# Narrower diagonal band, with the PSUM banks divided again between transposes and row accumulators, and new placement of the events that empty an accumulator

A Trainium2 kernel in raw Bass, reviewed for correctness before it was run.

## The reference

~~~python
import numpy as np
import jax
import jax.numpy as jnp
def _softmax(x, axis=-1):
    return jax.nn.softmax(x, axis=axis)
def _gelu(x):
    return jax.nn.gelu(x, approximate=True)
def _silu(x):
    return jax.nn.silu(x)
def _sigmoid(x):
    return jax.nn.sigmoid(x)
def _layernorm(x, axis=-1, eps=1e-05):
    m = jnp.mean(x, axis=axis, keepdims=True)
    v = jnp.var(x, axis=axis, keepdims=True)
    return (x - m) / jnp.sqrt(v + eps)
def _scatter_add(tgt, idx, src, axis=0):
    return tgt.at[idx].add(src)
def _segment_sum(src, seg, n):
    return jax.ops.segment_sum(src, seg, n)
kernel_name = 'mk_adj_preln_d1_adj_r2_a7ce50'
def setup_inputs(seed: int=0):
    np.random.seed(seed)
    _w = jnp.asarray
    def _rec_inputs():
        import jax
        import jax.numpy as jnp
        _gk = jax.random.key(seed)
        x = -0.0005207 + 1.001 * jax.random.normal(jax.random.fold_in(_gk, 1), (8192, 128), jnp.float32)
        _w = (1.0 + jnp.arange(8192, dtype=jnp.float32)) ** (-0.5)
        _w = _w / _w.mean()
        _pij = jnp.clip(0.000488281 * _w[:, None] * _w[None, :], 0.0, 1.0)
        _a = jax.random.uniform(jax.random.fold_in(_gk, 2), (8192, 8192)) < _pij
        _a = jnp.logical_or(_a, jnp.eye(8192, dtype=bool))
        _af = _a.astype(jnp.float32)
        _af = _af * jax.random.uniform(jax.random.fold_in(_gk, 3), (8192, 8192), jnp.float32, 0.05, 1)
        adj = _af
        return (x, adj)
    x, adj = _rec_inputs()
    def _L0_gnn_setup():
        import jax, jax.numpy as jnp
        import numpy as np
        N = 4096
        D_IN = 128
        D_OUT = 128
        key = jax.random.key(seed)
        k1, k2, k3 = jax.random.split(key, 3)
        x = jax.random.normal(k1, (N, D_IN), dtype=jnp.float32)
        adj = jax.random.uniform(k2, (N, N), dtype=jnp.float32)
        W = jax.random.normal(k3, (D_OUT, D_IN), dtype=jnp.float32) * (1.0 / np.sqrt(D_IN))
        return {'x': x, 'adj': adj, 'W': W}
    _L0_gnn_all = _L0_gnn_setup()
    _L0_gnn_in = {k: v for k, v in _L0_gnn_all.items() if k in ('W',)}
    del _L0_gnn_all
    return {'x': x, 'adj': adj, 'L0_gnn_W': _L0_gnn_in['W']}
def reference(x, adj, L0_gnn_W):
    import jax
    import jax.numpy as jnp
    def _L0_gnn_ref(x, adj, W):
        import jax, jax.numpy as jnp
        import numpy as np
        N = 4096
        D_IN = 128
        D_OUT = 128
        A_hat = adj + jnp.eye(adj.shape[0], dtype=adj.dtype)
        d_inv_sqrt = jnp.sum(A_hat, axis=1) ** (-0.5)
        A_norm = d_inv_sqrt[:, None] * A_hat * d_inv_sqrt[None, :]
        support = x @ W.T
        out = A_norm @ support
        return jax.nn.relu(out)
    h = jnp.maximum(_layernorm(x, axis=-1), 0.0)
    x = x + _L0_gnn_ref(h, adj, L0_gnn_W)
    return x
_drawn_inputs = setup_inputs
def setup_inputs(seed=0):
    import zlib
    import numpy as np
    out = dict(_drawn_inputs(seed))
    spreads = {}
    factors = {}
    for name, (base, spread) in spreads.items():
        noise = np.random.default_rng([zlib.crc32(name.encode()), seed]).standard_normal(out[name].shape)
        drawn = base * np.exp(spread * noise) if base else spread * noise
        out[name] = jnp.asarray(drawn.astype(out[name].dtype))
    for name, factor in factors.items():
        out[name] = (out[name] * factor).astype(out[name].dtype)
    return out
~~~

## The kernel before

This version deadlocked:

~~~text
DeadlockException: Deadlock detected!
simulate(): machine quiescent with 22 timeline(s) still parked — deadlock:
  core 0 I-10519: parked on SemWait { wait: SyncWait { sync_type: semaphore, id: 130, ant_name: Some("h_ready"), wait_mode: sem_ge_imm, wait_value: Some(5), wait_reg: None }, receive_overhead_ns: 12 }
  core 0 I-1279: parked on SemWait { wait: SyncWait { sync_type: semaphore, id: 104, ant_name: Some("block_in4"), wait_mode: sem_ge_imm, wait_value: Some(160), wait_reg: None }, receive_overhead_ns: 35 }
  core 0 I-1281: parked on DeviceAcquire { device: Engine { engine: Pool, component: WAIT_STAGE }, role: OTHER, parts: DeviceParts { mask: 65535, mode: 0 } }
  core 0 I-1283: parked on DeviceAcquire { device: Engine { engine: Pool, component: WAIT_STAGE }, role: OTHER, parts: DeviceParts { mask: 65535, mode: 0 } }
  core 0 I-1285: parked on DeviceAcquire { device: Engine { engine: Pool, component: WAIT_STAGE }, role: OTHER, parts: DeviceParts { mask: 65535, mode: 0 } }
  core 0 I-1287: parked on DeviceAcquire { device: Engine { engine: Pool, component: WAIT_STAGE }, role: OTHER, parts: DeviceParts { mask: 65535, mode: 0 } }
  core 0 I-1289: parked on DeviceAcquire { device: Engine { engine: Pool, component: WAIT_STAGE }, role: OTHER, parts: DeviceParts { mask: 65535, mode: 0 } }
  core 0 I-2159: parked on SemWait { wait: SyncWait { sync_type: semaphore, id: 102, ant_name: Some("block_in2"), wait_mode: sem_ge_imm, wait_value: Some(48), wait_reg: None }, receive_overhead_ns: 4 }
[cut]
~~~

~~~python
import concourse.bass as bass
from concourse import mybir
from contextlib import ExitStack
F32 = mybir.dt.float32
F32R = mybir.dt.float32r
ALU = mybir.AluOpType
ACT = mybir.ActivationFunctionType
AXX = mybir.AxisListType.X
P = 128
SUB = 4
B = P * SUB
BAND = 3
SLOTS = 10
NPT = 3
NAT = 4
NACC = BAND + 1
AHEAD = 2
class Plan:
    def __init__(self, groups):
        self.groups = groups
        self.loads, self.units, events = [], [], []
        at, where, arrived = 0.0, {}, []
        def event(pos, *what):
            events.append((pos, len(events), what))
        def load(i, j, summed, used):
            arrived.append(len(self.loads) + 1.0)
            self.loads.append((i, j, summed, used))
            return len(self.loads) - 1
        def products(blocks, start, span):
            nonlocal at
            n = len(blocks) * SUB
            for q in range(n):
                i, j = blocks[q // SUB]
                m = where[i, j]
                at = max(at, start + span * q / n, arrived[m])
                event(at, "unit", len(self.units))
                self.units.append((m, i, j, q % SUB))
                if q % SUB == SUB - 1:
                    if j == min(i + BAND, groups - 1):
                        event(at + 0.01, "park", i)
        for g in range(groups):
            held = [(i, g - 1) for i in range(max(0, g - 1 - BAND), g)] if g else []
            left = [(g, j) for j in range(g)]
            far = [(g, j) for j in range(g + BAND + 1, groups)]
            near = [(g, j) for j in range(min(g + BAND, groups - 1), g - 1, -1)]
            key = {b: (len(held) + m) / (len(held) + len(left)) for m, b in enumerate(left)}
            key |= {b: (m + 0.5) / len(far) for m, b in enumerate(far)}
            for b in sorted(key, key=key.get) + near:
                where[b] = load(*b, True, b not in far)
                for s in range(SUB):
                    event(arrived[-1] + s / SUB, "sum", where[b], s)
            start = g * groups + 1.0
            for k, what in enumerate(("normalise", "turn", "turned", "project")):
                event(start + k, what, g)
            products(held + left, start + 1.2, groups - 1.2)
            event((g + 1) * groups + 1.0, "scale", g)
        g = groups
        start = g * groups + 1.0
        products([(i, g - 1) for i in range(max(0, g - 1 - BAND), g)], start + 1.2, SUB)
        done = []
        for i in range(groups - BAND - 1):
            blocks = [(i, j) for j in range(i + BAND + 1, groups)]
            for b in blocks:
                where[b] = load(*b, False, True)
            products(blocks, at, len(blocks))
            event(at + 0.01, "gather", i)
            done.append((at, i))
        rest = [i for i in range(groups - BAND - 1, groups)]
        for i in rest:
            pos = start + 8 + 2 * (i - rest[0])
            event(pos, "gather", i)
            done.append((pos, i))
        for pos, i in done:
            event(pos + 0.6, "turn out", i)
            event(pos + 1.2, "finish", i)
        self.timeline = [what for _, _, what in sorted(events)]
        self.finishes = [w[1] for w in self.timeline if w[0] == "finish"]
        last_use, first = {}, {}
        for pos, e in enumerate(self.timeline):
            m = e[1] if e[0] == "sum" else self.units[e[1]][0] if e[0] == "unit" else None
            if m is not None:
                last_use[m] = pos
        holds = [None] * SLOTS
        self.slots, self.evicted = [], []
        for n in range(len(self.loads)):
            s = min(range(SLOTS), key=lambda s: (-1, s) if holds[s] is None else (last_use[holds[s]], s))
            self.slots.append(s)
            self.evicted.append(holds[s])
            holds[s] = n
def sums_on_act(n, s):
    return s % 2 == 0
def gcn_kernel(nc, x, adj, w, out):
    N, D = x.shape
    G = N // B
    EPS = 1e-5
    plan = Plan(G)
    units, timeline = plan.units, plan.timeline
    x_v = x.rearrange("(g s p) d -> g p s d", s=SUB, p=P)
    out_v = out.rearrange("(g s p) d -> g p s d", s=SUB, p=P)
    adj_v = adj.rearrange("(g s p) c -> g p s c", s=SUB, p=P)
    ctx = ExitStack()
    with ctx:
        def sb(name, shape, dt=F32):
            return ctx.enter_context(nc.sbuf_tensor(name, shape, dt))
        def pb(name):
            return ctx.enter_context(nc.psum_tensor(name, [P, B], F32))
        def sem(name):
            return ctx.enter_context(nc.semaphore(name))
        A = [sb(f"A{r}", [P, SUB, B]) for r in range(SLOTS)]
        Ah = [sb(f"Ah{r}", [P, B], F32R) for r in range(NAT)]
        Al = [sb(f"Al{r}", [P, B], F32R) for r in range(NAT)]
        Sh = sb("Sh", [P, G, SUB, D], F32R)
        Sl = sb("Sl", [P, G, SUB, D], F32R)
        parked = sb("parked", [P, G, B])
        partial = sb("partial", [P, G, SUB, G])
        degree = sb("degree", [P, G, SUB])
        factor = sb("factor", [P, G, SUB])
        minus_half = sb("minus_half", [P, SUB])
        ident = sb("ident", [P, P])
        w_rows = sb("w_rows", [P, D])
        wT = sb("wT", [P, P])
        xg = sb("xg", [P, SUB, D])
        h = sb("h", [P, SUB, D])
        hT = sb("hT", [P, B])
        raw = sb("raw", [P, SUB, D])
        scaled = sb("scaled", [P, SUB, D])
        stats = sb("stats", [P, SUB, 6])
        moments = sb("moments", [P, SUB, 2])
        variance = sb("variance", [P, SUB])
        minus_mean = sb("minus_mean", [P, SUB])
        rstd = sb("rstd", [P, SUB])
        shift = sb("shift", [P, SUB])
        junk = sb("junk", [P, 2, B], mybir.dt.bfloat16)
        total, fin = hT, scaled
        pt = [pb(f"pt{r}") for r in range(NPT)]
        acc = [pb(f"acc{r}") for r in range(NACC)]
        aux = pb("aux")
        block_in = [sem(f"block_in{r}") for r in range(SLOTS)]
        w_in = sem("w_in")
        x_in = sem("x_in")
        stored = sem("stored")
        ident_ready = sem("ident_ready")
        consts_ready = sem("consts_ready")
        wT_made = sem("wT_made")
        wT_ready = sem("wT_ready")
        eye_added = sem("eye_added")
        transposed = sem("transposed")
        high_ready = sem("high_ready")
        low_ready = sem("low_ready")
        multiplied = sem("multiplied")
        act_summed = sem("act_summed")
        dve_summed = sem("dve_summed")
        parked_ready = sem("parked_ready")
        stats_ready = sem("stats_ready")
        moments_ready = sem("moments_ready")
        var_ready = sem("var_ready")
        rstd_ready = sem("rstd_ready")
        shift_ready = sem("shift_ready")
        h_ready = sem("h_ready")
        h_turned = sem("h_turned")
        hT_ready = sem("hT_ready")
        projected = sem("projected")
        raw_ready = sem("raw_ready")
        degree_ready = sem("degree_ready")
        factor_ready = sem("factor_ready")
        scaled_ready = sem("scaled_ready")
        sh_ready = sem("sh_ready")
        s_ready = sem("s_ready")
        total_ready = sem("total_ready")
        out_turned = sem("out_turned")
        relu_ready = sem("relu_ready")
        fin_ready = sem("fin_ready")
        act_sum_no, dve_sum_no = {}, {}
        for e in timeline:
            if e[0] == "sum":
                to = act_sum_no if sums_on_act(*e[1:]) else dve_sum_no
                to[e[1:]] = len(to) + 1
        act_sums_by, dve_sums_by, diagonal_by = {}, {}, {}
        for (n, s), k in act_sum_no.items():
            act_sums_by[n] = k
        for (n, s), k in dve_sum_no.items():
            dve_sums_by[n] = k
        group_of = [i for i, _, _, _ in plan.loads]
        last_unit = {}
        for k, (n, i, j, t) in enumerate(units):
            last_unit[n] = k
        uses = []
        for n in range(len(plan.loads)):
            m = plan.evicted[n]
            uses.append(1 if m is None else uses[m] + 1)
        parks = [e[1] for e in timeline if e[0] == "park"]
        gathers = [e[1] for e in timeline if e[0] == "gather"]
        rereads = G - BAND - 1
        def first_of_run(k):
            return k == 0 or units[k][1] != units[k - 1][1]
        opened = {}
        bank_of = []
        user, emptied, seen = [None] * NACC, [0] * NACC, 0
        open_bank = {}
        second = set()
        ends = {}
        for e in timeline:
            if e[0] == "unit":
                k = e[1]
                i = units[k][1]
                if i not in open_bank:
                    b = i % NACC
                    opened[k] = emptied[b]
                    open_bank[i] = b
                bank_of.append(open_bank[i])
                ends[i] = k
            elif e[0] == "park" or (e[0] == "gather" and e[1] < rereads):
                seen += 1
                emptied[open_bank.pop(e[1])] = seen
        bank_last = set()
        tail = {}
        for k, u in enumerate(units):
            i = u[1]
            phase = plan.loads[u[0]][2]
            tail[i, phase] = k
        bank_last = set(tail.values())
        row_end = tail
        def gather_no(m):
            return gathers.index([i for i in gathers if i < rereads][m - 1]) + 1
        def block_there(eng, n):
            eng.wait_ge(block_in[plan.slots[n]], 16 * uses[n])
        block = ctx.enter_context(nc.Block())
        @block.sync
        def _(sp):
            sp.dma_start(w_rows[:], w[:, :]).then_inc(w_in, 16)
            for n, (i, j, summed, used) in enumerate(plan.loads):
                if summed and n % G == 0:
                    g = n // G
                    if g >= 1:
                        sp.wait_ge(h_ready, g)
                    sp.dma_start(xg[:], x_v[g]).then_inc(x_in, 16)
                m = plan.evicted[n]
                if m is not None:
                    if m in act_sums_by:
                        sp.wait_ge(act_summed, act_sums_by[m])
                    if m in dve_sums_by:
                        sp.wait_ge(dve_summed, dve_sums_by[m])
                    if m in last_unit:
                        sp.wait_ge(transposed, last_unit[m] + 1)
                sp.dma_start(A[plan.slots[n]][:], adj_v[i][:, :, j * B:(j + 1) * B]).then_inc(
                    block_in[plan.slots[n]], 16)
        @block.gpsimd
        def _(pool):
            nc.gpsimd.memset(ident[:], 0.0).then_inc(consts_ready, 1)
            pool.wait_ge(consts_ready, 1)
            nc.gpsimd.affine_select(out=ident[:], in_=ident[:], compare_op=ALU.not_equal, fill=1.0, base=0,
                                    pattern=[[-1, P]], channel_multiplier=1).then_inc(ident_ready, 1)
            nc.gpsimd.memset(minus_half[:], -0.5).then_inc(consts_ready, 1)
            pool.wait_ge(ident_ready, 1)
            pool.wait_ge(consts_ready, 2)
            eyes, fins = 0, 0
            for e in timeline:
                if e[0] == "sum" and plan.loads[e[1]][0] == plan.loads[e[1]][1]:
                    n, s = e[1:]
                    block_there(pool, n)
                    tile = A[plan.slots[n]][:, s, s * P:(s + 1) * P]
                    nc.gpsimd.tensor_tensor(out=tile, in0=tile, in1=ident[:], op=ALU.add).then_inc(eye_added, 1)
                elif e[0] == "normalise":
                    g = e[1]
                    pool.wait_ge(var_ready, g + 1)
                    if g >= 1:
                        pool.wait_ge(h_ready, g)
                    nc.gpsimd.tensor_tensor(out=rstd[:], in0=variance[:], in1=minus_half[:],
                                            op=ALU.pow).then_inc(rstd_ready, 1)
                    pool.wait_ge(rstd_ready, g + 1)
                    nc.gpsimd.tensor_tensor(out=shift[:], in0=minus_mean[:], in1=rstd[:],
                                            op=ALU.mult).then_inc(shift_ready, 1)
                elif e[0] == "scale":
                    g = e[1]
                    pool.wait_ge(degree_ready, g + 1)
                    nc.gpsimd.tensor_tensor(out=factor[:, g, :], in0=degree[:, g, :], in1=minus_half[:],
                                            op=ALU.pow).then_inc(factor_ready, 1)
                    pool.wait_ge(factor_ready, g + 1)
                    pool.wait_ge(raw_ready, g + 1)
                    nc.gpsimd.tensor_tensor(out=scaled[:], in0=raw[:],
                                            in1=factor[:, g, :].unsqueeze(2).broadcast_to([P, SUB, D]),
                                            op=ALU.mult).then_inc(scaled_ready, 1)
                    pool.wait_ge(scaled_ready, g + 1)
                    nc.gpsimd.tensor_copy(Sh[:, g], scaled[:]).then_inc(sh_ready, 1)
                    pool.wait_ge(sh_ready, g + 1)
                    nc.gpsimd.tensor_tensor(out=Sl[:, g], in0=scaled[:], in1=Sh[:, g].bitcast(F32),
                                            op=ALU.subtract).then_inc(s_ready, 1)
                elif e[0] == "finish":
                    fins += 1
                    pool.wait_ge(relu_ready, fins)
                    pool.wait_ge(x_in, 16 * (G + fins))
                    nc.gpsimd.tensor_tensor(out=fin[:], in0=fin[:], in1=xg[:], op=ALU.add).then_inc(fin_ready, 1)
        @block.scalar
        def _(act):
            act.wait_ge(wT_made, 1)
            nc.scalar.copy(wT[:], aux[:, 0:P]).then_inc(wT_ready, 1)
            fins = 0
            for e in timeline:
                if e[0] == "unit":
                    k = e[1]
                    act.wait_ge(transposed, k + 1)
                    if k >= NAT:
                        act.wait_ge(multiplied, k - NAT + 1)
                    nc.scalar.copy(Ah[k % NAT][:], pt[k % NPT][:]).then_inc(high_ready, 1)
                elif e[0] == "sum" and sums_on_act(*e[1:]):
                    n, s = e[1:]
                    i, j = plan.loads[n][:2]
                    block_there(act, n)
                    if i == j:
                        act.wait_ge(eye_added, SUB * i + s + 1)
                    no = act_sum_no[n, s]
                    if no > 2:
                        act.wait_ge(act_summed, no - 2)
                    nc.scalar.activation(junk[:, no % 2, :], A[plan.slots[n]][:, s, :], ACT.Copy,
                                         accum_out=partial[:, i, s, j:j + 1]).then_inc(act_summed, 1)
                elif e[0] == "normalise":
                    g = e[1]
                    act.wait_ge(shift_ready, g + 1)
                    for s in range(SUB):
                        last = nc.scalar.activation(h[:, s, :], xg[:, s, :], ACT.Relu, bias=shift[:, s:s + 1],
                                                    scale=rstd[:, s:s + 1])
                    last.then_inc(h_ready, 1)
                elif e[0] == "turned":
                    g = e[1]
                    act.wait_ge(h_turned, g + 1)
                    nc.scalar.copy(hT[:], aux[:]).then_inc(hT_ready, 1)
                elif e[0] == "project":
                    g = e[1]
                    act.wait_ge(projected, g + 1)
                    if g >= 1:
                        act.wait_ge(scaled_ready, g)
                    nc.scalar.copy(raw[:], aux[:]).then_inc(raw_ready, 1)
                elif e[0] == "finish":
                    i = e[1]
                    act.wait_ge(out_turned, fins + 1)
                    if fins >= 1:
                        act.wait_ge(stored, 16 * fins)
                    for s in range(SUB):
                        last = nc.scalar.activation(fin[:, s, :], aux[:, s * D:(s + 1) * D], ACT.Relu,
                                                    scale=factor[:, i, s:s + 1])
                    last.then_inc(relu_ready, 1)
                    if fins == 0:
                        act.wait_ge(h_ready, G)
                    else:
                        act.wait_ge(fin_ready, fins)
                    act.dma_start(xg[:], x_v[i]).then_inc(x_in, 16)
                    fins += 1
                    act.wait_ge(fin_ready, fins)
                    act.dma_start(out_v[i], fin[:]).then_inc(stored, 16)
            act.wait_ge(stored, 16 * G)
        @block.vector
        def _(dve):
            fins = 0
            for e in timeline:
                if e[0] == "unit":
                    k = e[1]
                    dve.wait_ge(high_ready, k + 1)
                    nc.vector.tensor_tensor(out=Al[k % NAT][:], in0=pt[k % NPT][:], in1=Ah[k % NAT][:].bitcast(F32),
                                            op=ALU.subtract).then_inc(low_ready, 1)
                elif e[0] == "sum" and not sums_on_act(*e[1:]):
                    n, s = e[1:]
                    i, j = plan.loads[n][:2]
                    block_there(dve, n)
                    if i == j:
                        dve.wait_ge(eye_added, SUB * i + s + 1)
                    nc.vector.tensor_reduce(partial[:, i, s, j:j + 1], A[plan.slots[n]][:, s, :], AXX,
                                            ALU.add).then_inc(dve_summed, 1)
                elif e[0] == "normalise":
                    g = e[1]
                    dve.wait_ge(x_in, 16 * (g + 1))
                    if g >= 1:
                        dve.wait_ge(h_ready, g)
                    for s in range(SUB):
                        last = nc.vector.bn_stats(stats[:, s, :], xg[:, s, :])
                    last.then_inc(stats_ready, 1)
                    dve.wait_ge(stats_ready, g + 1)
                    for s in range(SUB):
                        last = nc.vector.bn_aggr(moments[:, s, :], stats[:, s, :])
                    last.then_inc(moments_ready, 1)
                    dve.wait_ge(moments_ready, g + 1)
                    nc.vector.tensor_scalar(minus_mean[:], moments[:, :, 0], -1.0, None, ALU.mult)
                    nc.vector.tensor_scalar(variance[:], moments[:, :, 1], EPS, None, ALU.add).then_inc(var_ready, 1)
                elif e[0] == "scale":
                    g = e[1]
                    lasts = [n for n in range(len(plan.loads)) if group_of[n] == g and plan.loads[n][2]]
                    dve.wait_ge(act_summed, max(act_sums_by[n] for n in lasts))
                    dve.wait_ge(dve_summed, max(dve_sums_by[n] for n in lasts))
                    nc.vector.tensor_reduce(degree[:, g, :], partial[:, g, :, :], AXX, ALU.add).then_inc(degree_ready, 1)
                elif e[0] == "park":
                    i = e[1]
                    dve.wait_ge(multiplied, row_end[i, True] + 1)
                    nc.vector.tensor_copy(parked[:, i, :], acc[i % NACC][:]).then_inc(parked_ready, 1)
                elif e[0] == "gather":
                    i = e[1]
                    if fins >= 1:
                        dve.wait_ge(out_turned, fins)
                    if i < rereads:
                        dve.wait_ge(multiplied, row_end[i, False] + 1)
                        nc.vector.tensor_tensor(out=total[:], in0=acc[i % NACC][:], in1=parked[:, i, :],
                                                op=ALU.add).then_inc(total_ready, 1)
                    else:
                        dve.wait_ge(parked_ready, parks.index(i) + 1)
                        nc.vector.tensor_copy(total[:], parked[:, i, :]).then_inc(total_ready, 1)
                    fins += 1
        @block.tensor
        def _(pe):
            def turn_unit(k):
                n, i, j, t = units[k]
                if t == 0:
                    block_there(pe, n)
                    if i == j:
                        pe.wait_ge(eye_added, SUB * (i + 1))
                if k >= NPT:
                    pe.wait_ge(low_ready, k - NPT + 1)
                for s in range(SUB):
                    last = nc.tensor.transpose(pt[k % NPT][:, s * P:(s + 1) * P],
                                               A[plan.slots[n]][:, s, t * P:(t + 1) * P], ident[:])
                last.then_inc(transposed, 1)
            pe.wait_ge(w_in, 16)
            pe.wait_ge(ident_ready, 1)
            nc.tensor.transpose(aux[:, 0:P], w_rows[:], ident[:]).then_inc(wT_made, 1)
            fins = 0
            turned = 0
            for e in timeline:
                if e[0] == "unit":
                    k = e[1]
                    n, i, j, t = units[k]
                    while turned < min(k + AHEAD + 1, len(units)):
                        turn_unit(turned)
                        turned += 1
                    if k in opened and opened[k]:
                        if opened[k] <= G:
                            pe.wait_ge(parked_ready, opened[k])
                        else:
                            pe.wait_ge(total_ready, gather_no(opened[k] - G))
                    if t == 0:
                        pe.wait_ge(s_ready, j + 1)
                    pe.wait_ge(low_ready, k + 1)
                    bank = acc[i % NACC]
                    a, b = Ah[k % NAT], Al[k % NAT]
                    nc.tensor.matmul(bank[:], Sh[:, j, t, :], a[:], start=k in opened, stop=False)
                    nc.tensor.matmul(bank[:], Sh[:, j, t, :], b[:], start=False, stop=False)
                    nc.tensor.matmul(bank[:], Sl[:, j, t, :], a[:], start=False,
                                     stop=k in bank_last).then_inc(multiplied, 1)
                elif e[0] == "turn":
                    g = e[1]
                    pe.wait_ge(h_ready, g + 1)
                    pe.wait_ge(wT_ready, 1)
                    if g >= 1:
                        pe.wait_ge(raw_ready, g)
                    for s in range(SUB):
                        last = nc.tensor.transpose(aux[:, s * P:(s + 1) * P], h[:, s, :], ident[:])
                    last.then_inc(h_turned, 1)
                elif e[0] == "project":
                    g = e[1]
                    pe.wait_ge(hT_ready, g + 1)
                    for s in range(SUB):
                        last = nc.tensor.matmul(aux[:, s * D:(s + 1) * D], hT[:, s * P:(s + 1) * P], wT[:],
                                                start=True, stop=True)
                    last.then_inc(projected, 1)
                elif e[0] == "turn out":
                    pe.wait_ge(total_ready, fins + 1)
                    if fins == 0:
                        pe.wait_ge(raw_ready, G)
                    else:
                        pe.wait_ge(relu_ready, fins)
                    for s in range(SUB):
                        last = nc.tensor.transpose(aux[:, s * P:(s + 1) * P], total[:, s * P:(s + 1) * P], ident[:])
                    last.then_inc(out_turned, 1)
                    fins += 1
def kernel(x, adj, L0_gnn_W):
    import numpy as np
    import concourse.bacc as bacc
    from concourse.bass_utils import run_bass_kernel_spmd
    nc = bacc.Bacc("TRN2", target_bir_lowering=False, num_devices=1, dynamic_dma_scratch_size=1024)
    arrays = {"x": np.ascontiguousarray(x), "adj": np.ascontiguousarray(adj), "w": np.ascontiguousarray(L0_gnn_W)}
    aps = [nc.dram_tensor(n, a.shape, mybir.dt.from_np(a.dtype), kind="ExternalInput").ap() for n, a in arrays.items()]
    out = nc.dram_tensor("out", arrays["x"].shape, F32, kind="ExternalOutput").ap()
    gcn_kernel(nc, *aps, out)
    return run_bass_kernel_spmd(nc, [arrays], core_ids=[0]).results[0]["out"]
~~~

## The change

The GCN layer streams the adjacency once. It keeps a band of blocks near the diagonal in SBUF until their support group exists, and rereads only the far upper blocks at the end. The edit narrows the band from 3 to 2 so that held blocks no longer fill all ten slots, and gives the freed accumulator bank to the transpose ring. Park and gather events move to the position of the row's last unit, so a bank is emptied before the next row that needs it opens.

~~~diff
--- before.py
+++ after.py
@@ -8,11 +8,11 @@
 AXX = mybir.AxisListType.X
 P = 128
 SUB = 4
 B = P * SUB
-BAND = 3
+BAND = 2
 SLOTS = 10
-NPT = 3
+NPT = 4
 NAT = 4
 NACC = BAND + 1
 AHEAD = 2
 class Plan:
@@ -36,9 +36,9 @@
                 event(at, "unit", len(self.units))
                 self.units.append((m, i, j, q % SUB))
                 if q % SUB == SUB - 1:
                     if j == min(i + BAND, groups - 1):
-                        event(at + 0.01, "park", i)
+                        event(at, "park", i)
         for g in range(groups):
             held = [(i, g - 1) for i in range(max(0, g - 1 - BAND), g)] if g else []
             left = [(g, j) for j in range(g)]
             far = [(g, j) for j in range(g + BAND + 1, groups)]
@@ -62,9 +62,9 @@
             blocks = [(i, j) for j in range(i + BAND + 1, groups)]
             for b in blocks:
                 where[b] = load(*b, False, True)
             products(blocks, at, len(blocks))
-            event(at + 0.01, "gather", i)
+            event(at, "gather", i)
             done.append((at, i))
         rest = [i for i in range(groups - BAND - 1, groups)]
         for i in rest:
             pos = start + 8 + 2 * (i - rest[0])
~~~

## The check

The check is the build for the chip, then a run in the instruction-level simulator with its race detector on. The run must end, and the outputs must be finite and agree with the reference within bounds. The ways it can end:

A. it passes
B. a data race: two accesses to the same memory (SBUF, PSUM or DRAM) that nothing orders, a PSUM bank conflict among them
C. a semaphore race: a wait that different increments can meet, or an increment or clear that is not ordered with a wait and can change what the wait sees
D. deadlock or hang: instructions wait on each other for ever, whether the build finds the cycle, the simulator stops, or the run times out
E. NaN or inf turns up in an output or on the way
F. wrong values: finite, but they differ from the reference by more than the check allows
G. a read of memory that was never written or still holds another tile's data, or an access out of bounds
H. the build refuses the kernel: no space, an operand or instruction that the hardware rules do not allow, or a check of the builder such as low-precision accumulation
I. the chip stops the program with an error

## The review, before the run

Here G = 16. Pool, ACT, DVE and PE walk one sorted `timeline` and SP walks `plan.loads`, so a hang needs a wait on something later in that list, or a load whose evicted slot is used later.

**Slots.** With BAND = 3, phase 4 began with 4+3+2+1 = 10 held blocks in 10 slots. Load 64 had to evict (0,3), the second use of slot 2, which matches the parked wait `block_in2` >= 48. With BAND = 2 the held set is 3+2+1 = 6.

The worst phases are the late ones. For g = 13, in time relative to 16g, load m of `left` arrives at 1+m. The last held units fall at 2.89, 3.82 and 4.74, and left block m is last used at 5.67+0.925m. The live blocks found by each load number 6, 7, 7, 7 and so on, at most 7. The near loads at 14, 15 and 16 find 6. For g = 14 the load at 3 finds 7. Ten slots suffice, and the minimum-`last_use` eviction always finds a block finished before `sum(n,0)`.

**PE lookahead.** `while turned < min(k + AHEAD + 1, len(units))` makes PE wait for the block of unit k+2. Only g = 1 asks early: unit 2 at 21.9 needs load 22, due at 23. Loads 20 to 22 evict loads 10 to 12, which ACT and DVE finished summing before 14. No `turn` or `project` lies between 21.9 and 23, so ACT and DVE advance to unit 4. Closed.

**Transpose ring.** Unit k+2 waits for `low_ready` >= k-1 with NPT = 4, and PE already waited for `low_ready` >= k. DVE reads `pt` after `high_ready`, so ACT and DVE never share a bank at once.

**Accumulators.** There are three banks, `b = i % NACC`. In phase g the first held block is (g-3, g-1), which ends row g-3 and parks it. Row g then opens the same bank behind `parked_ready` >= g-2.

The tight place is the start of the rereads. Unit (15,15,3), park 15 and row 0's first unit all sit at 261.87, and rows 15 and 0 share bank 0. Insertion order breaks the tie as unit, park, unit, so `opened` is 16 and PE waits for all parks. The old +0.01 would have opened row 0 before that park. Row 1 waits for 14, row 2 for 15, and row 3 for `gather_no(1)` = 4, because gathers 13, 14 and 15 come first. `start=k in opened` restarts each bank once per run.

**Output tail.** `total` needs the previous `out_turned` before the next gather. Gathers fall at 265, 267, 269, 274.6 and onward. The closest pair is rows 11 and 12, 0.75 apart, while turn out follows a gather by 0.6. Finish 11 (+1.2) precedes turn out 12 (+1.35), which needs its `relu_ready`. No cycle.

**Aliases.** `total` is `hT`: DVE's first write follows `multiplied` of units issued after `project` 15. `fin` is `scaled`: ACT's first write follows `out_turned`, which follows PE's `s_ready` 16 wait. The reread gather has no direct wait on `parked`, but PE's wait for 16 parks precedes row 0's products.

**Semaphores.** `x_in` grows from SP, each load after the first gated by `h_ready`, and then from ACT after `h_ready` G; pool's 16*(G+fins) is unambiguous. `block_in` uses are serialised by eviction waits on sums and `transposed`. `stored` is waited before `fin` is rewritten, and at the end. `eye_added` counts 4i+s+1 match the diagonal order.

**Build and space.** PSUM is 4+3+1 = 8 banks, each one 2 KiB tensor. SBUF is unchanged from a version that built.

**Values.** Columns j<i, i..i+2 and j>=i+3 cover each row once. The identity enters only diagonal blocks, which are never reread. `partial` is full before `degree`. The transposed layout, the two factors and the high/low split agree with the reference. Degrees are positive.

**Least trust.** The ties at equal `at` and the whole reread and finish tail deserve least trust, because the deadlocked run never reached them. By hand they hold.

A 0.82, B 0.04, C 0.02, D 0.06, E 0.01, F 0.03, G 0.01, H 0.01, I 0.00

Forecast: A

## The result

The version passed the check.

## Why

The earlier run and this one are the only runs shown, and together they settle that slot pressure was survivable at BAND = 2.

**The old cycle.** With BAND = 3, phase 4 began with 4+3+2+1 = 10 held blocks in ten slots. Load 64 therefore had to replace (0,3).

In code order, SP stands at load 64. It waits on `transposed` for the last unit of (0,3) before it issues the DMA. ACT stands at the first sum of load 64, which sorts before its `normalise` of group 4, since both are at 65.0 and the sum was inserted first. PE stands at `turn` of group 4 at 66, before the held units from 66.2. Its lookahead of two reaches only t = 0 and 1 of (0,3).

So ACT waits for SP's load, SP waits for PE's transposes, and PE waits for ACT's `h_ready`. The parked waits `block_in2` >= 48 and `h_ready` >= 5 fit this. The list is cut, and no SP wait is printed.

**Slots now.** With BAND = 2 the held set is 3+2+1 = 6. In phase 13 the live count found by a new load peaks at 7, and by the same count no other phase goes higher. The `min` over `last_use` therefore always finds a block that is already finished.

**Accumulators.** With `NACC = BAND + 1` = 3, row g reopens the bank of row g-3 behind `pe.wait_ge(parked_ready, opened[k])`. The tight place is the step into the rereads. Rows 15 and 0 share bank 0, and the last unit of (15,15), the park of row 15 and the first unit of row 0 all have the same position, 261.87.

`event(at, "park", i)` keeps the tie exact, and the insertion number sorts it as unit, park, unit. `opened` is then 16, so PE waits for the park. With the old `at + 0.01`, row 0 would have been recorded first, behind park 12. Its `start=k in opened` matmul could have overwritten row 15 before DVE read it (not run). At BAND = 3 rows 15 and 0 used banks 3 and 0, so the offset was harmless at this step.

The gather offset mattered less. Row 3 is the first to need a gather, and it comes two rows after gather 0. `gather_no(1)` is 4, because gathers 13, 14 and 15 precede it.

**Transpose ring.** The banks are 4+3+1 = 8. Raising NPT to 4 without narrowing the band would have asked for 9. `pe.wait_ge(low_ready, k - NPT + 1)` holds each `pt` bank until DVE has finished with it, and DVE follows ACT through `high_ready`.

**Output tail.** Gathers 11 and 12 are only 0.75 apart, but turn out follows its gather by 0.6. Turn out 11 therefore comes before gather 12, which waits on `out_turned`. An offset above 0.75 would have put DVE's gather 12 ahead of that turn out in the timeline (not run).

**Not settled.** The four changed lines (BAND, NPT, the park position, the gather position) were edited together, and no run leaves one out. Whether BAND = 2 alone fails, and how, rests on reading. How far the live count could grow before a hang was also not run.

## On a chip

The precision of the F32R matmuls on silicon is not shown.

## The review in hindsight

The forecast was right. Two steps decided it. The first was the slot count: it explained the earlier hang by ten held blocks in ten slots, tied that to `block_in2` >= 48, and then bounded the new live count at 7.

The second was the tie at 261.87. The review saw that rows 15 and 0 share bank 0 when NACC is 3, and read the sort key as unit, park, unit. It noted that "The old +0.01 would have opened row 0 before that park." That explains why an edit that looks cosmetic belongs with the narrower band.

It also checked the lookahead at g = 1, the one place where PE asks for a block before its planned arrival, instead of assuming that free slots were enough.

One real gap is small. The review did not discuss increments placed only on the last instruction of a run, such as `minus_mean` having no `then_inc` while Pool relies on `var_ready`. Those lines were unchanged and the run passed with the race detector on, so the gap did not upset the forecast.

## What to carry to other kernels

When one sorted schedule drives every engine, count the blocks still live at each new load against the slots, and check that the block to be replaced has its last use earlier in that schedule. When a ring of accumulator banks shrinks, list again which rows share a bank, phase boundaries included. Look there at events with equal or slightly offset positions, because the sort order decides which wait value the opening matmul gets.
